# A change to a kernel

A Trainium2 kernel in raw Bass. Each change is traced through the code before it is run; then its result is given, and at the end why.

## The inputs

From the reference program:

~~~python
kernel_name = 'mk_prb_d2_jaxref_r8_1ea637'
~~~

The reference program's inputs, by name, type and shape:

~~~text
L0_attn_input_tensor: float32 [8, 512, 128]
L0_attn_in_proj_w: float32 [512, 128]
L0_attn_conv_w: float32 [256, 4]
L0_attn_conv_b: float32 [256]
L0_attn_x_proj_w: float32 [40, 256]
L0_attn_dt_proj_w: float32 [256, 8]
L0_attn_dt_proj_b: float32 [256]
L0_attn_A_log: float32 [256, 16]
L0_attn_D_skip: float32 [256]
L0_attn_out_proj_w: float32 [128, 256]
L0_attn_ln0_g: float32 [128]
L0_attn_ln0_b: float32 [128]
L0_attn_q_w: float32 [128, 128]
L0_attn_q_b: float32 [128]
L0_attn_k_w: float32 [128, 128]
L0_attn_k_b: float32 [128]
L0_attn_w_g: float32 [128, 1]
L0_attn_proj_w: float32 [128, 128]
L0_attn_proj_b: float32 [128]
L0_attn_fl_w: float32 [128, 128]
L0_attn_fl_b: float32 [128]
L0_attn_lni_g: float32 [128]
L0_attn_lni_b: float32 [128]
L0_attn_ln1_g: float32 [128]
L0_attn_ln1_b: float32 [128]
L0_attn_d1_w: float32 [512, 128]
L0_attn_d1_b: float32 [512]
L0_attn_d2_w: float32 [128, 512]
L0_attn_d2_b: float32 [128]
L0_attn_ln2_g: float32 [128]
L0_attn_ln2_b: float32 [128]
L0_ffn_W1: float32 [8, 128, 512]
L0_ffn_b1: float32 [8, 512]
L0_ffn_W2: float32 [8, 512, 128]
L0_ffn_b2: float32 [8, 128]
L0_ffn_Wr: float32 [128, 8]
L0_ffn_br: float32 [8]
L0_ffn_gamma: float32 [128]
L0_ffn_beta: float32 [128]
L1_attn_wq: float32 [1024, 128]
L1_attn_bq: float32 [1024]
L1_attn_wk: float32 [1024, 128]
L1_attn_bk: float32 [1024]
L1_attn_wv: float32 [1024, 128]
L1_attn_bv: float32 [1024]
L1_attn_wo: float32 [128, 1024]
L1_attn_bo: float32 [128]
L1_ffn_Wg: float32 [128, 8]
L1_ffn_bg: float32 [8]
L1_ffn_W1: float32 [8, 128, 512]
L1_ffn_W2: float32 [8, 512, 128]
L1_ffn_W3: float32 [8, 128, 512]
~~~

## The kernel

This version passes the check below. Parts that the changes do not touch are left out, as marked.

~~~python
from contextlib import ExitStack
import numpy as np
import concourse.bass as bass
from concourse import mybir
ALU = mybir.AluOpType
ACT = mybir.ActivationFunctionType
AX = mybir.AxisListType
F32 = mybir.dt.float32
BF16 = mybir.dt.bfloat16
U32 = mybir.dt.uint32
I32 = mybir.dt.int32
B, S, D = 8, 512, 128
# ... lines 13 to 16 left out
STATES = 16
# ... lines 18 to 20 left out
HEADS, DK = 16, 64
# ... lines 22 to 51 left out
        self.sem, self.per, self.unit, self.lead = ctx.enter_context(nc.semaphore(name)), per, unit, lead
    def at(self, b, k=None):
        k = self.per if k is None else k
        return b * (self.per * self.unit) + (self.lead * self.per + k) * self.unit
# ... lines 56 to 59 left out
        self.whole, self.sem, self.base, self.per = signal, signal.sem, base, per
    def at(self, b, k=None):
        return self.whole.at(b, self.base + (self.per if k is None else k))
# ... lines 63 to 74 left out
def build(nc, xT, weights, vecs, conv_rows, dt_w, a_log, moe, experts,
          row_biases, cos, sin, identity, causal, row_of, in_u_w, outT):
    ctx = ExitStack()
    with ctx:
# ... lines 79 to 199 left out
        scan_d = signal("scan_d", STATES)
# ... lines 201 to 283 left out
        ys_d = signal("ys_d")
        yt_mm = signal("yt_mm")
        out_d = signal("out_d")
        n1 = Norm(ctx, nc, "norm_x", X[:, :], x_in, 1e-5, xn, FT[:, :], stats[:, 0, :, 0:TILES])
        n0 = Norm(ctx, nc, "norm_0", M0, m0_d, 1e-12, CX, CSQ, stats[:, 1, :, 0:TILES])
        ni = Norm(ctx, nc, "norm_i", H, h_d, 1e-12, CX, CSQ, None)
        n_1 = Norm(ctx, nc, "norm_1", M1, m1_d, 1e-12, CX, CSQ, stats[:, 2, :, 0:TILES])
        n_2 = Norm(ctx, nc, "norm_2", M2, m2_d, 1e-12, CX, CSQ, stats[:, 3, :, 0:TILES])
        nf = Norm(ctx, nc, "norm_f", YF, yf_d, 1e-5, CX, CSQ, stats[:, 4, :, 0:TILES])
        nx = Norm(ctx, nc, "norm_x2", X2[:, :], x2_d, 1e-5, CX, CSQ, stats[:, 5, :, 0:TILES])
        qk_stats = stats[:, 6, :, :]
        g_stats = stats[:, 7, :, 0:1]
        norms = (n1, n0, ni, n_1, n_2, nf, nx)
        by_pe = [u_mm, r_mm, dt_mm, bc_mm, dp_mm, b_mm, c_mm, m_mm, q_mm, k_mm, qk_ss_mm, qs_mm, ks_mm, is_mm, qw_mm, proj_mm, fl_mm,
                 d1_mm, d2_mm, lg_mm, wb_mm, e1_mm, e2_mm, v_mm, pj_mm, sc_mm, pt_mm, pv_mm, ot_mm, wo_mm, gl_mm,
                 xtok_mm, rank_mm, xt_mm, gg_mm, ug_mm, dn_mm, yt_mm] + [n.by_pe for n in norms]
        by_act = [biased, u_silu, r_silu, soft, da_exp, qsq_d, ksq_d, q_gelu, g_act, d1_gelu, rt_act,
                  e1_gelu, v_copy, p_exp, pt_copy, ot_copy, gt_act, sl_act, xtok_c, xt_copy, yo_copy] + [n.s_square for n in norms]
        by_dve = [qk_root, kn_d, qp_d, kp_d, xn_done, dt_copy, bc_split, relu_d, delta_d, wide_d, db_mul, scan_d, hc_mul, m0_d, h_d, qn_d, gu_d,
                  gk_d, lni_d, hsm_d, m1_d, h2_d, m2_d, l0a_d, xm_d, rt_d, wb_d, yf_d, l0f_d, x2_d, xn2_d, rot_d,
                  nm_d, rec_d, o_d, x3_d, gt_d, pick_d, place_d, kept_d, sx_d, hh_d, out_d] + [n.by_dve for n in norms]
        by_pool = [du_d, skip_y, y_add, y_gate, xnb_d, rope_d, xw_d, ys_d]
        by_sp = [x_in, xb_in, *ew_in, out_st, idx_rd, swap_in, tile_rd, *mw_in, xg_in, *yo_st]
        F_STEPS = 29
        X_AFTER = {0: 1, 1: 2, 2: 3, 6: 4, 7: 5, 8: 6, 10: 7, 11: 8, 15: 9, 16: 10, 18: 11}
        TOKEN_PARTS = [("gate", 0), ("up", 0)]
        for i_ in range(1, MOE_TILES):
            TOKEN_PARTS += [("gate", i_), ("up", i_), ("down", i_ - 1)]
        TOKEN_PARTS.append(("down", MOE_TILES - 1))
        PARTS_AFTER = (0,1,2,1,2,1,2,1,2,1,2,1,2,2,2,1,2,1,2,1,1,1,1,2,2,1,2,1,2,1)
        assert len(PARTS_AFTER) == F_STEPS + 1 and sum(PARTS_AFTER) == len(TOKEN_PARTS) - 2
        EARLY = 2
        EARLY_AT = {23: ((0, 0),), 24: ((0, 1),), 25: ((0, 2), (1, 0)), 26: ((1, 1),), 27: ((1, 2),)}
        PHASE_1 = [("o", 0), ("x", 0), ("t", TOKEN_PARTS[0]), ("t", TOKEN_PARTS[1]), ("f", -1)]
        PHASE_1 += [("t", u) for u in TOKEN_PARTS[2:2 + PARTS_AFTER[0]]]
        part_ = 2 + PARTS_AFTER[0]
        for p in range(F_STEPS):
            PHASE_1.append(("f", p))
            PHASE_1 += [("t", u) for u in TOKEN_PARTS[part_:part_ + PARTS_AFTER[p + 1]]]
            part_ += PARTS_AFTER[p + 1]
            if p in X_AFTER:
                PHASE_1.append(("x", X_AFTER[p]))
            PHASE_1 += [("s", piece) for piece in EARLY_AT.get(p, ())]
        F_USES = {}
        for key, of, bank, read in (
                ("mean_x", "f", FM, (n1.s_centred, 1)), ("mamba", "b", FC, (m0_d, 1)),
                ("mean_0", "b", FB, (n0.s_centred, 1)),
                ("var_x", "f", FM, (n1.s_root, 1)), ("var_0", "b", FC, (rt_d, 1)),
                ("spread_x", "f", FM, (xn_done, 1)), ("spread_0", "b", FB, (h_d, 1)),
                ("u0", "f", FM, (u_silu, 1)), ("q", "b", FC, (qp_d, 1)), ("k", "b", FB, (kp_d, 1)),
                ("mean_i", "b", FM, (ni.s_centred, 1)), ("ss", "b", FM, (qk_root, 2)),
                ("spread_q", "b", FC, (qn_d, 1)), ("spread_k", "b", FB, (kn_d, 1)), ("spread_i", "b", FM, (lni_d, 1)),
                ("qw", "b", FC, (g_act, 1)), ("wb", "b", FB, (wb_d, 1)), ("u1", "f", FM, (u_silu, 2)),
                ("proj", "b", FB, (hsm_d, 1)), ("r0", "f", FM, (r_silu, 1)), ("fl", "b", FC, (m1_d, 1)),
                ("r1", "f", FM, (r_silu, 2)), ("mean_1", "b", FB, (n_1.s_centred, 1)),
                ("var_1", "b", FC, (n_1.s_root, 1)), ("bc", "f", FM, (bc_split, 2)), ("spread_1", "b", FB, (h2_d, 1)),
                ("dt", "f", FM, (dt_copy, 1)), ("d1_0", "b", FB, (d1_gelu, 1)), ("d1_1", "b", FC, (d1_gelu, 2)),
                ("d1_2", "b", FB, (d1_gelu, 3)), ("d1_3", "b", FC, (d1_gelu, 4)), ("d2", "b", FM, (m2_d, 1)),
                ("mean_2", "b", FB, (n_2.s_centred, 1)), ("dp0", "f", FM, (relu_d, 1)), ("var_2", "b", FC, (n_2.s_root, 1)),
                ("dp1", "f", FM, (relu_d, 2)),
                ("spread_2", "b", FB, (l0a_d, 1)),
                ("up0", "b", FC, (e1_gelu, 1)), ("up1", "b", FB, (e1_gelu, 2)), ("up2", "b", FC, (e1_gelu, 3)),
                ("up3", "b", FB, (e1_gelu, 4)), ("down0", "b", FM, (yf_d, 4)), ("up4", "b", FC, (e1_gelu, 5)),
                ("up5", "b", FB, (e1_gelu, 6)), ("up6", "b", FC, (e1_gelu, 7)), ("up7", "b", FB, (e1_gelu, 8)),
                ("down1", "b", FM, (yf_d, 5)), ("mean_f", "b", FB, (nf.s_centred, 1)), ("var_f", "b", FB, (nf.s_root, 1)),
                ("spread_f", "b", FB, (l0f_d, 1)), ("mean_n", "b", FB, (nx.s_centred, 1)),
                ("var_n", "b", FB, (nx.s_root, 1)), ("spread_n", "b", FB, (xn2_d, 1))):
            F_USES[key] = (of, bank, read)
        F_BANK = {key: bank for key, (of, bank, read) in F_USES.items()}
        n1.key, n0.key, ni.key, n_1.key, n_2.key, nf.key, nx.key = "x0i12fn"
        def read_before(key, of):
            keys = list(F_USES)
            for k in reversed(keys[:keys.index(key)]):
                if F_USES[k][0] in of and F_USES[k][1] is F_USES[key][1]:
                    return F_USES[k][0], F_USES[k][2]
            return None
        N_TILES = HEADS * TILES
        PER_PAIR = 2 * TILES
        STEPS = N_TILES // 2
        RING = [G[1], G[0], FM, G[4]]
# ... lines 364 to 370 stand in the diff
        PIECES = {s_: [] for s_ in range(STEPS)}
        for n_ in range(FIRST, STATES):
            at_ = (n_ - FIRST) * STEPS / (STATES - FIRST)
            for part_ in range(3):
                PIECES[int(at_ + (0.0, 0.7, 1.45)[part_])].append((n_, part_))
        PICKS_AT = {s_: [] for s_ in range(STEPS)}
        for n_ in range(FIRST, STATES):
            d_ = next(s_ for s_ in PIECES if (n_, 0) in PIECES[s_])
            h_ = next(s_ for s_ in PIECES if (n_, 2) in PIECES[s_])
            PICKS_AT[d_].append((n_, 0))
            PICKS_AT[max(d_ + 1, h_ - 1)].append((n_, 1))
        def tile_of(n):
            return n % 2, n // 2 % TILES
        def column(n):
            h, t = tile_of(n)
            return h * TILES + t
        MISC = FC
        guest = {}
        for s_ in range(STEPS):
            j_, t_ = s_ // TILES, s_ % TILES
            if s_ < 2:
                guest[s_] = (("proj", 2 + s_), (biased, 3 + s_))
            if t_ in PROJECT_AT and j_ + 2 < PAIRS:
                m_ = 2 * (j_ + 2) + PROJECT_AT.index(t_)
                guest[s_] = (("proj", m_), (biased, m_ + 1))
            if t_ == OUT_STEP and j_:
                guest[s_] = (("out", j_ - 1), (ot_copy, j_))
            if s_ == RETURN_STEP:
                guest[s_] = (("return", 0), (out_d, 0))
            if s_ in TURN_STEPS and s_ not in guest:
                g_ = TURN_STEPS.index(s_)
                guest[s_] = (("turn", g_), (xt_copy, g_ + 1))
        ring_bank, ring_free = {}, {}
        for n_ in range(N_TILES):
            ring_bank["score", n_] = RING[n_ % 4]
            ring_free["score", n_] = [(p_exp, n_ - 3)] if n_ >= 4 else [[(biased, 1)], [], [], [(biased, 2)]][n_]
        freed_ = []
        for s_, (key, freed) in guest.items():
            ring_bank[key], ring_free[key], freed_ = MISC, freed_, [freed]
        ring_bank["out", PAIRS - 1], ring_free["out", PAIRS - 1] = MISC, freed_
        for m_ in range(2):
            ring_bank["proj", m_], ring_free["proj", m_] = RING[(0, 3)[m_]], []
        assert len(set(k for k, _ in guest.values())) == len(guest)
        assert all(("turn", g_) in ring_bank for g_ in range(TURNS)) and all(("proj", m_) in ring_bank for m_ in range(2 * PAIRS))
        def ot_slot(j):
            if j < 4:
                return EW[:, :, :].rearrange("p k c -> p (k c)")[:, j * S:(j + 1) * S]
            if j < 7:
                return MW[:, SLOTS - 1, (j - 4) * S:(j - 3) * S]
            return OT
        block = ctx.enter_context(nc.Block())
        def laps(eng, front, phase_1, phase_2, late=None, finish=None):
            front(0)
            phase_1(0, None, 1)
            if late is not None:
                late()
            phase_2(0, 1, None)
            with eng.Fori(1, B - 1) as b:
                phase_1(b, b - 1, b + 1)
                phase_2(b, b + 1, b - 1)
            phase_1(B - 1, B - 2, None)
            phase_2(B - 1, None, B - 2)
            phase_1(None, B - 1, None)
            if finish is not None:
                finish(B - 1)
        def each_step(b, t, f, filter_step, token_use, front_start, attention_end, early_scan):
            for kind, k in PHASE_1:
                if kind == "f" and b is not None:
                    filter_step(b, k, f)
                if kind == "t" and t is not None:
                    token_use(t, k[0], k[1], b)
                if kind == "o" and t is not None:
                    attention_end(t, b)
                if kind == "x" and f is not None:
                    front_start(f, k, b)
                if kind == "s" and f is not None:
                    early_scan(f, k[0], k[1], b)
        @block.sync
        def _(sp):
            for s in by_sp:
                s.head_start(sp)
# ... lines 452 to 525 left out
            def phase_2(b, f, t):
                for m in range(2 * PAIRS):
                    swap_pairs(b, m)
                    if t is not None and m == STORE_AFTER:
                        store_out(t)
                    if m == ROWS_AFTER:
# ... lines 532 to 541 left out
        def _(pe):
# ... lines 543 to 627 left out
            def main_b(b, n, filtered):
                if n == EARLY:
# ... lines 630 to 737 left out
            def token_use(b, part, i, following):
                if part == "gate":
                    gate_rows(b, i)
                elif part == "up":
# ... lines 742 to 791 left out
            def values_in(b, f):
                for n in range(2 * TILES):
                    if n >= len(V_BANK):
                        pe.wait_ge(v_copy.sem, v_copy.at(b, n + 1 - len(V_BANK)))
                    elif n == 2 and f is not None:
                        pe.wait_ge(db_mul.sem, db_mul.at(f, EARLY))
# ... lines 798 to 865 left out
            def early_scan(f, n, part, b):
                if part == 0:
                    front_b(f, n, b, FM)
                elif part == 1:
# ... lines 870 to 877 left out
            def phase_2(b, f, t):
# ... lines 879 to 882 left out
                if f is not None:
                    main_b(f, EARLY, b)
                values_in(b, f)
                rows_out(b)
                if f is not None:
                    main_c(f, EARLY)
# ... lines 889 to 894 left out
                for s in range(STEPS):
                    j, t_ = s // TILES, s % TILES
                    key = guest[s][0] if s in guest else (None, None)
# ... lines 898 to 900 left out
                    if f is not None:
                        for n, part in PICKS_AT[s]:
                            if part == 0:
# ... lines 904 to 907 left out
                    if s == 0 and f is not None:
                        pe.wait_ge(hc_mul.sem, hc_mul.at(f, EARLY))
# ... lines 910 to 919 left out
                    if t_ == 0 and s + 2 < STEPS:
                        scores(b, s + 2)
                    weigh_values(b, 2 * s)
                    if t_ and s + 2 < STEPS:
                        scores(b, s + 2)
                weigh_values(b, N_TILES - 1)
# ... lines 926 to 941 left out
        def _(act):
# ... lines 943 to 950 left out
            def front_start(f, p, b):
# ... lines 952 to 964 left out
                elif p in (9, 10):
                    h = p - 9
                    if h == 0:
                        act.wait_ge(scan_d.sem, scan_d.at(f - 1))
# ... lines 969 to 976 left out
            def front_step(b, n, halves=(0, 1)):
                if n == 0 and halves[0] == 0:
                    act.wait_ge(delta_d.sem, delta_d.at(b))
                if n >= 2 and halves[0] == 0:
                    act.wait_ge(scan_d.sem, scan_d.at(b, n - 1))
# ... lines 982 to 1035 left out
            def token_use(b, part, i, following):
                if part == "down":
                    rows_done(b, i)
                if part != "gate":
# ... lines 1040 to 1062 left out
            def exponentials(b, n, f):
# ... lines 1064 to 1068 left out
                if n == 0 and f is not None:
                    act.wait_ge(y_add.sem, y_add.at(f, EARLY))
# ... lines 1071 to 1088 left out
            def early_scan(f, n, part, b):
                if part == 0:
# ... lines 1091 to 1093 left out
            def phase_2(b, f, t):
                if f is not None:
                    front_step(f, EARLY)
# ... lines 1097 to 1104 left out
                for s in range(STEPS):
                    copy_turned(b, 2 * s)
                    key = guest[s][0] if s in guest else (None, None)
                    if s + 1 < STEPS:
                        exponentials(b, 2 * s + 2, f)
                    if f is not None:
                        for n, part in PIECES[s]:
                            if part == 0:
                                front_step(f, n, (0,))
                    copy_turned(b, 2 * s + 1)
                    if f is not None:
                        for n, part in PIECES[s]:
                            if part == 0:
                                front_step(f, n, (1,))
                    if s + 1 < STEPS:
# ... lines 1120 to 1134 left out
        def _(dve):
# ... lines 1136 to 1230 left out
            def front_step(b, n, part, b_bank=FB, c_bank=FB, early=False):
                if part == 0:
# ... lines 1233 to 1236 left out
                elif part == 1:
                    dve.wait_ge(db_mul.sem, db_mul.at(b, n + 1))
                    dve.wait_ge(da_exp.sem, da_exp.at(b, 2 * n + 2))
                    dve.tensor_tensor_scan(HS[:, :, :].rearrange("p h s -> p (h s)"), DA[:, n % 2, :, :].rearrange("p h s -> p (h s)"),
                                           D1[:, :, :].rearrange("p h s -> p (h s)"), 0.0, ALU.mult, ALU.add).then_inc(scan_d.sem, 1)
                else:
                    dve.wait_ge(scan_d.sem, scan_d.at(b, n + 1))
# ... lines 1244 to 1250 left out
                    else:
# ... lines 1252 to 1256 left out
                        if n in (0, EARLY):
                            dve.wait_ge(dn_mm.sem, dn_mm.at(b - 2))
                    dve.tensor_tensor(hc, HS[:, :, :], c_bank[:, :].unsqueeze(1).to_broadcast([P, HALVES, S]), ALU.mult).then_inc(hc_mul.sem, 1)
            def early_scan(f, n, part, b):
                front_step(f, n, part, FM, FC, True)
# ... lines 1262 to 1381 left out
            def token_use(b, part, i, following):
                if part != "up":
# ... lines 1384 to 1512 left out
            def phase_2(b, f, t):
                rotate(b, 0)
                gate_logits(b)
                if f is not None:
                    front_step(f, EARLY, 0)
                rotate(b, 1)
                gate_top(b)
                if f is not None:
                    front_step(f, EARLY, 1)
# ... lines 1522 to 1524 left out
                if f is not None:
                    front_step(f, EARLY, 2)
                for s in range(STEPS):
                    j, t_ = s // TILES, s % TILES
                    key = guest[s][0] if s in guest else (None, None)
                    if s + 1 < STEPS:
# ... lines 1531 to 1542 left out
                    if f is not None:
                        for n, part in PIECES[s]:
                            front_step(f, n, part)
# ... lines 1546 to 1550 left out
            def front(b):
                for p in range(12):
                    front_start(b, p, None)
                for n in range(STATES):
                    for part in range(3):
                        front_step(b, n, part, FB, FC)
            def late():
                dve.wait_ge(s_late, n_late)
                q_w, q_b = w("wq", 0, HEADS * DK), V_[:, VECS["bq"][0]:VECS["bq"][0] + PAIRS]
                dve.tensor_scalar(q_w, q_w, DK ** -0.5, None, ALU.mult).then_inc(s_made, 1)
                dve.tensor_scalar(q_b, q_b, DK ** -0.5, None, ALU.mult).then_inc(s_made, 1)
                dve.wait_ge(s_made, 17)
            def finish(t):
                give_back(t, G[0])
            laps(dve, front, phase_1, phase_2, late, finish)
        @block.gpsimd
        def _(pool):
            for s in by_pool:
                s.head_start(pool)
            pool.wait_ge(s_const, n_loads)
            pool.tensor_tensor(conv_w[:, TAPS - 1, :], conv_w[:, TAPS - 1, :], in_u, ALU.mult).then_inc(s_made, 1)
            def front_skip(b):
                pool.wait_ge(m_mm.sem, m_mm.at(b - 1))
                pool.wait_ge(u_silu.sem, u_silu.at(b))
                pool.sem_inc(pool_passed, 1)
                for h in range(HALVES):
                    pool.tensor_scalar(Y[:, h, :], US[:, h, :], vec("D_skip", h), None, ALU.mult).then_inc(skip_y.sem, 1)
            def front_du(b):
                pool.wait_ge(db_mul.sem, db_mul.at(b - 1))
                pool.wait_ge(delta_d.sem, delta_d.at(b))
                pool.tensor_tensor(DU[:, :, :], DELTA[:, :, :], US[:, :, :], ALU.mult).then_inc(du_d.sem, 1)
            def front_copy(b):
                pool.wait_ge(yf_d.sem, yf_d.at(b - 1))
                pool.wait_ge(xn_done.sem, xn_done.at(b))
                pool.sem_inc(pool_passed, 1)
                pool.tensor_copy(XNB[:, :], xn).then_inc(xnb_d.sem, 1)
            def front_step(b, n, early=False):
                if n == 0:
                    pool.wait_ge(skip_y.sem, skip_y.at(b))
                else:
                    pool.wait_ge(y_add.sem, y_add.at(b, n))
                pool.wait_ge(hc_mul.sem, hc_mul.at(b, n + 1))
                pool.tensor_tensor(Y[:, :, :], Y[:, :, :], HC_EARLY if early else HC[:, n % 2, :, :], ALU.add).then_inc(y_add.sem, 1)
            def front_end(b):
                pool.wait_ge(y_add.sem, y_add.at(b))
                pool.wait_ge(r_silu.sem, r_silu.at(b))
                pool.tensor_tensor(Y[:, :, :], Y[:, :, :], SR[:, :, :], ALU.mult).then_inc(y_gate.sem, 1)
            def add_rotated(b, m):
                rotated = QK[:, m // 2 % 2, m % 2, :]
                pool.wait_ge(biased.sem, biased.at(b, m + 1))
                pool.tensor_tensor(rotated, rotated, cos_t[:, :], ALU.mult).then_inc(rope_d.sem, 1)
                pool.wait_ge(rope_d.sem, rope_d.at(b, 2 * m + 1))
                pool.wait_ge(swap_in.sem, swap_in.at(b, 2 * m + 2))
                pool.tensor_tensor(rotated, rotated, REG[:, 8 + m % 2, :], ALU.add).then_inc(rope_d.sem, 1)
            def gather(t, n):
                if n == 0:
                    for k in range(SLOTS):
                        pool.wait_ge(yo_st[k].sem, yo_st[k].at(t))
                    pool.wait_ge(kept_d.sem, kept_d.at(t))
                    pool.wait_ge(yt_mm.sem, yt_mm.at(t - 1))
                    pool.sem_inc(pool_passed, 1)
                k, c = n // TILES, n % TILES
                pool.indirect_dma_start(out=YG[:, k, c, :], out_offset=None, in_=y_rows,
                                        in_offset=bass.IndirectOffsetOnAxis(ap=place_kept[:, k, c:c + 1], axis=0)).then_inc(yg_in.sem, 16)
            def add_picks(t):
                pool.wait_ge(yg_in.sem, yg_in.at(t))
                pool.tensor_tensor(YS, YG[:, 0, :, :], YG[:, 1, :, :], ALU.add).then_inc(ys_d.sem, 1)
            def weigh_rows(b):
                pool.wait_ge(xg_in.sem, xg_in.at(b - 1))
                pool.wait_ge(gt_d.sem, gt_d.at(b))
                pool.wait_ge(xtok_c.sem, xtok_c.at(b))
                for k, rows in enumerate(picked_rows):
                    if k:
                        pool.wait_ge(xw_d.sem, xw_d.at(b, k))
                    pool.tensor_tensor(rows[:, :, :], XTOK[:, :, :], gate_s[:, :, 27 + k:28 + k].to_broadcast([P, TILES, D]), ALU.mult).then_inc(xw_d.sem, 1)
            def scatter(b, n):
                if n == 0:
                    pool.wait_ge(s_rows, 17)
                    pool.wait_ge(xw_d.sem, xw_d.at(b))
                    pool.wait_ge(place_d.sem, place_d.at(b))
                    pool.sem_inc(pool_passed, 1)
                k, c = n // TILES, n % TILES
                pool.indirect_dma_start(out=x_rows, out_offset=bass.IndirectOffsetOnAxis(ap=place_i[:, k, c:c + 1], axis=0),
                                        in_=picked_rows[k][:, c, :], in_offset=None).then_inc(sc_in.sem, 16)
            def phase_1(b, t, f):
                if f is not None:
                    front_skip(f)
                    front_du(f)
# ... lines 1639 to 1665 stand in the diff
            def front(b):
                front_skip(b)
                front_du(b)
                front_copy(b)
                for n in range(STATES):
                    front_step(b, n)
                front_end(b)
            def late():
                pool.wait_ge(s_late, n_late)
            def finish(t):
                for n in range(PICKS * TILES):
                    gather(t, n)
                add_picks(t)
            laps(pool, front, phase_1, phase_2, late, finish)
def lay_out(inputs):
    L0, L1 = "L0_attn_", "L1_attn_"
    g = {k: np.asarray(v) for k, v in inputs.items()}
    def stack_rows(t):
        n = t.shape[0] // P
        return t.reshape(n, P, -1).transpose(1, 0, 2).reshape(P, -1)
    in_w, x_w = g[L0 + "in_proj_w"].T, g[L0 + "x_proj_w"].T
    bc = x_w[:, RANK:]
    named = {
        "in_res": in_w[:, INNER:],
        "x_bc": stack_rows(np.concatenate([bc, bc, bc], 1)), "x_dt": stack_rows(x_w[:, :RANK]),
        "out_proj": stack_rows(g[L0 + "out_proj_w"].T), "q": g[L0 + "q_w"].T, "k": g[L0 + "k_w"].T,
        "proj": g[L0 + "proj_w"].T, "fl": g[L0 + "fl_w"].T, "d1": g[L0 + "d1_w"].T, "d2": stack_rows(g[L0 + "d2_w"].T),
        "router": g["L0_ffn_Wr"], "gate": g["L1_ffn_Wg"],
        "wq": g[L1 + "wq"].T, "wk": g[L1 + "wk"].T,
        "wv": g[L1 + "wv"].T, "wo": stack_rows(g[L1 + "wo"].T),
    }
    weights = np.concatenate([named[k] for k in WEIGHTS], 1)
    vecs = {"dt_b": g[L0 + "dt_proj_b"], "gamma": g["L0_ffn_gamma"], "beta": g["L0_ffn_beta"]}
    for k in VECS:
        if k not in vecs:
            vecs[k] = g[(L1 if k in ("bq", "bk", "bv", "bo") else L0) + k]
    columns = np.concatenate([vecs[k].reshape(-1, P).T for k in VECS], 1)
    e_w1, e_w2 = g["L0_ffn_W1"], g["L0_ffn_W2"]
    experts = np.concatenate([
        e_w1, e_w2.reshape(EXPERTS, CHUNKS, P, D).transpose(0, 2, 1, 3).reshape(EXPERTS, P, -1),
        g["L0_ffn_b1"].reshape(EXPERTS, CHUNKS, P).transpose(0, 2, 1), g["L0_ffn_b2"][:, :, None]], 2)
    row_biases = np.concatenate([g["L0_ffn_br"], g["L1_ffn_bg"], np.arange(EXPERTS, dtype=np.float32),
                                 np.arange(TILES, dtype=np.float32) * MOE_ROWS, np.arange(20, dtype=np.float32)])
    moe = np.concatenate([g["L1_ffn_W1"], g["L1_ffn_W3"], g["L1_ffn_W2"].reshape(EXPERTS, CHUNKS, P, D).transpose(0, 2, 1, 3).reshape(EXPERTS, P, -1)], 2)
    theta = np.float32(10000.0) ** (np.arange(0, DK, 2, dtype=np.float32) / np.float32(DK))
    freqs = np.arange(S, dtype=np.float32)[:, None] * (np.float32(1.0) / theta)[None, :]
    angle = np.concatenate([freqs, freqs], -1).T
    sign = np.where(np.arange(DK) % 2 == 0, np.float32(-1), np.float32(1))[:, None]
    cos = np.tile(np.cos(angle), (2, 1)).astype(np.float32)
    sin = np.tile((np.sin(angle) * sign).reshape(DK // 2, 2, S)[:, ::-1].reshape(DK, S), (2, 1)).astype(np.float32)
    causal = np.where(np.arange(P)[None, :] > np.arange(P)[:, None], np.float32(MASKED), np.float32(0))
    row_of = (np.arange(96)[:, None] % 32 == np.arange(2 * STATES)[None, :]).astype(np.float32)
    arrays = {
        "xT": g[L0 + "input_tensor"].transpose(0, 2, 1), "weights": weights, "vecs": columns,
        "conv_rows": g[L0 + "conv_w"].T, "dt_w": g[L0 + "dt_proj_w"].T,
        "a_log": g[L0 + "A_log"].reshape(HALVES, P, STATES).transpose(1, 0, 2),
        "moe": moe,
        "experts": experts, "row_biases": row_biases, "cos": cos, "sin": sin,
        "identity": np.eye(P, dtype=np.float32), "causal": causal, "row_of": row_of, "in_u_w": in_w[:, :INNER],
    }
    return {k: np.ascontiguousarray(v) for k, v in arrays.items()}
def program(nc, shapes):
    args = [nc.dram_tensor(k, s, F32, kind="ExternalInput").ap() for k, s in shapes.items()]
    out = nc.dram_tensor("outT", (B, D, S), F32, kind="ExternalOutput").ap()
    build(nc, *args, out)
def kernel(**inputs):
    import concourse.bacc as bacc
    from concourse.bass_utils import run_bass_kernel_spmd
    arrays = lay_out(inputs)
    nc = bacc.Bacc("TRN2", target_bir_lowering=False, num_devices=1)
    program(nc, {k: v.shape for k, v in arrays.items()})
    r = run_bass_kernel_spmd(nc, [arrays], core_ids=[0])
    return np.ascontiguousarray(r.results[0]["outT"].transpose(0, 2, 1))
~~~

## The check

Each version is built for the chip and then run in the instruction-level simulator with its race detector on. The run must end, and the outputs must be finite and agree with the reference within bounds. A version can fail by a data race, a semaphore race, a deadlock, NaN or inf, wrong values, a read of memory that it has not written, or a refusal by the build. The simulator fills memory that was never written with NaN and refuses most reads of bytes that still belong to an earlier tile.

## Change 1, to the kernel above

~~~diff
--- before.py
+++ after.py
@@ -364,7 +364,10 @@
         V_BANK = [G[2], G[3], FM, G[0]]
         PROJECT_AT, OUT_STEP = (2, 3), 1
         PLACE_AT, NUMBER_AT, KEEP_AT, RETURN_STEP = 2, 9, 19, 12
-        GATHER_AT, ADD_AT, WEIGH_AT, SCATTER_AT = (1, 4, 5, 6, 9, 12, 13, 14), 17, 15, (20, 21, 22, 25, 28, 29, 30, 33)
+        ROWS_WITH = {EARLY: (("gather", 0), ("gather", 1)), EARLY + 1: (("gather", 2), ("gather", 3)), EARLY + 2: (("gather", 4), ("gather", 5)),
+                     EARLY + 3: (("gather", 6), ("gather", 7)), EARLY + 4: (("weigh", 0), ("add", 0)),
+                     EARLY + 5: (("scatter", 0), ("scatter", 1)), EARLY + 6: (("scatter", 2), ("scatter", 3)),
+                     EARLY + 7: (("scatter", 4), ("scatter", 5)), EARLY + 8: (("scatter", 6), ("scatter", 7))}
         STORE_AFTER, ROWS_AFTER = 9, 11
         TURN_STEPS = (24, 26, 27, 28)
         FIRST = EARLY + 1
@@ -1639,27 +1642,34 @@
                     front_copy(f)
                     for n in range(EARLY):
                         front_step(f, n, True)
+            def moved_rows(b, f, t, k):
+                if k not in ROWS_WITH:
+                    return
+                if f is not None:
+                    pool.wait_ge(scan_d.sem, scan_d.at(f, k + 1))
+                for what, i in ROWS_WITH[k]:
+                    if what == "gather" and t is not None:
+                        gather(t, i)
+                    elif what == "add" and t is not None:
+                        add_picks(t)
+                    elif what == "weigh":
+                        weigh_rows(b)
+                    elif what == "scatter":
+                        scatter(b, i)
             def phase_2(b, f, t):
                 add_rotated(b, 0)
                 add_rotated(b, 1)
+                moved_rows(b, f, t, EARLY)
                 if f is not None:
                     front_step(f, EARLY)
-                for n in range(N_TILES):
-                    s = n // 2
-                    key = guest[s][0] if n % 2 == 0 and s in guest else (None, None)
-                    if t is not None and n in GATHER_AT:
-                        gather(t, GATHER_AT.index(n))
-                    if t is not None and n == ADD_AT:
-                        add_picks(t)
-                    if n == WEIGH_AT:
-                        weigh_rows(b)
-                    if n in SCATTER_AT:
-                        scatter(b, SCATTER_AT.index(n))
+                for s in range(STEPS):
+                    key = guest[s][0] if s in guest else (None, None)
                     if key[0] == "proj":
                         add_rotated(b, key[1])
-                    if f is not None and n % 2:
-                        for k, part in PIECES[s]:
-                            if part == 2:
+                    for k, part in PIECES[s]:
+                        if part == 2:
+                            moved_rows(b, f, t, k)
+                            if f is not None:
                                 front_step(f, k)
                 if f is not None:
                     front_end(f)
~~~

### Trace

1. The hunks in order, without judgement.
   - Hunk 1 replaces the Pool schedule constants `GATHER_AT, ADD_AT, WEIGH_AT, SCATTER_AT` with the table `ROWS_WITH`. The table is keyed by filter state k, from EARLY to EARLY+8. `STORE_AFTER, ROWS_AFTER = 9, 11` stay as they are.
   - Hunk 2 adds `moved_rows`, which waits on `scan_d` and then issues gather, add, weigh or scatter. These touch YG, YS, picked_rows, x_rows, y_rows, yg_in, ys_d, xw_d and sc_in.
   - In the same hunk `moved_rows(b, f, t, EARLY)` comes before `front_step(f, EARLY)`. The loop over 64 tiles becomes a loop over STEPS, with `add_rotated` first in each step and the part-2 pieces after it.

2. Sizes come first. TILES is S/128 = 4, since `tile_of` and `stats` use 4 tiles of 128 tokens. So N_TILES = 16*4 = 64, STEPS = 32, and PAIRS = 8 (16 heads, two per 128 partitions). EARLY = 2 and FIRST = 3. The table holds gathers 0..7 at k = 2..5, weigh and add at k = 6, and scatters 0..7 at k = 7..10. That is 8 of each row move, as before, and none is lost or repeated.

3. Next, where each k falls. Part 2 of state n sits at int((n-3)*32/13 + 1.45).
   - k=3 gives 1, k=4 gives 3 (2.46+1.45 = 3.91), k=5 gives 6 (6.37), and k=6 gives 8 (8.83).
   - k=7 gives 11 (11.30), k=8 gives 13 (13.76), k=9 gives 16 (16.22), and k=10 gives 18 (17.23+1.45 = 18.68).
   - Scatters 0 and 1 therefore come at step 11, 2 and 3 at 13, 4 and 5 at 16, and 6 and 7 at 18. The old scatter places n = 20..33 were steps 10..16, with the last one at step 16.

4. Could the new wait `pool.wait_ge(scan_d.sem, scan_d.at(f, k + 1))` hang by itself? The `front_step(f, k)` that follows already waits `hc_mul.at(f, k + 1)`, and Vector issues hc_mul only after `dve.wait_ge(scan_d.sem, scan_d.at(b, n + 1))`. The scan wait is met strictly earlier than a wait Pool already had at the same place, so it adds no cycle.

5. Is `scan_d` a semaphore race with the new waiter? Its increments come from `then_inc(scan_d.sem, 1)` on the Vector scans and from that engine's head start, since it is listed in `by_dve`. One engine increments it, in order, and nothing printed clears it. A wait for a count has one meaning.

6. Gather order. Gathers 0 and 1 now run before `front_step(f, EARLY)` and before `add_rotated(b, 2)`. The waits inside `gather` for n == 0 (`yo_st`, `kept_d`, `yt_mm.at(t - 1)`) travel with it. The bytes of YG are allocated in lines left out, so whether they overlap a filter buffer is not visible. The printed users of YG are `gather` and `add_picks`, and `add_picks` waits `yg_in.at(t)`.

7. Weigh and add at step 8. The old places were n=15 and n=17. Both lay after filter state 5 (n = 13) and before state 6's Pool add, with rotation 7 (step 7) already done. The new place has the same neighbours, in the order weigh then add. The result YS is wanted by the guest "return" at step 12, which is later.

8. Scatter order against the rotations on the same Pool queue. Guests give `m_ = 2 * (j_ + 2) + PROJECT_AT.index(t_)` for t_ in (2, 3).
   - j=3 gives m=10 at step 14 and m=11 at step 15.
   - j=4 gives m=12 at step 18 and m=13 at step 19.
   - Old order: rotation 11 (n=30), last scatter (n=33), rotation 12 (n=36). All eight scatters were issued before rotation 12.
   - New order at step 18: `add_rotated(b, 12)` runs first, and only then the pieces, where k=10 issues scatters 6 and 7. The last two scatters have moved behind rotation 12.

9. What does rotation 12 need? `add_rotated` waits `swap_in.at(b, 2 * m + 2)`, a signal listed in `by_sp`. The SP queue provides it from `swap_pairs(b, 12)`. In SP's phase_2 the loop reads `for m in range(2 * PAIRS): swap_pairs(b, m)`, and after m = 11 comes `if m == ROWS_AFTER:`. So swap 12 stands behind that block on SP.

10. What does the `ROWS_AFTER` block wait for? Its body is left out.
    - The printed neighbours narrow it. `xg_in` is an SP signal, `weigh_rows` waits `xg_in.at(b - 1)` before overwriting picked_rows, and `scatter` writes `x_rows` with `sc_in`. The guest "turn" runs at steps 24 to 28, ending in `xt_copy`.
    - A load of the scattered rows that feeds those turns has to follow the complete `sc_in` count of all eight scatters. The Trainium skill's DMA page says a DMA that reads what an earlier one wrote must have the issuing engine wait on the earlier one's completion semaphore. The issuing engine here would be SP.
    - The name and the value 11 match the old order exactly: the block lies between swap 11 and swap 12, as the last scatter lay between rotations 11 and 12.

11. If that is the block, the cycle closes as follows.
    - SP after m=11 waits for sc_in of all eight scatters.
    - Pool at step 18 waits for swap_in of m=12 before it can issue scatters 6 and 7.
    - SP issues swap 12 only after its block.
    - Neither queue can move, whatever the timing. It happens in the first `phase_2(0, 1, None)`, because scatter depends neither on t nor, for its position, on f.

12. Could swap 12 be issued early, or the wait be partial? The call stands in the loop with argument m, and SP handles its waits in order. A partial wait could not cover a load of rows that the scatters place at arbitrary indices. Only a block that does something other than read x_rows would escape.

13. Other places, briefly. With f None in the last phase_2, the piece loop still runs for moved_rows, so gathers and scatters are issued. With t None in the first one, gather and add are skipped. No operand shape or engine changes anywhere, so nothing new meets a hardware rule.

14. Weighing. The scan wait is dominated by the older hc_mul wait, and gathers and weighing keep their own waits. The serious finding is that scatters 6 and 7 moved behind rotation 12, while SP's rows block stands ahead of swap 12. Its body is unseen, yet the data flow leaves little else for it to be. The forecast is a deadlock in the first batch's second phase.

Verdict before the run: it deadlocks (chance of passing: 17 in 100).

### Result

The version deadlocked.

~~~text
DeadlockException: Deadlock detected!
simulate(): machine quiescent with 9 timeline(s) still parked — deadlock:
  Core 0: SP waits for PL, PL waits for SP.
  The program has branches, so an instruction said to be still to come may never run.
  Core 0: SP is stuck at I-200 (EventSemaphore, just before kernel.py:472): sc_in (Sem213) is 96 and must be >= 128. PL I-12048 (DMACopy, kernel.py:1636) would add 16, but comes 2 instructions after I-12044, where PL is stuck; 17 more instructions would add to it.
  Core 0: PL is stuck at I-12044 (TensorTensor, kernel.py:1607): swap_in (Sem188) is 1408 and must be >= 1440. SP I-206 (DMACopy, kernel.py:528) would add 16, but comes 4 instructions after I-200, where SP is stuck; 71 more instructions would add to it.
  Core 0: PE is stuck at I-2508 (Matmult, kernel.py:842): pt_copy (Sem195) is 168 and must be >= 169. ACT I-6790 (Activation, kernel.py:1083) would add 1, but comes 2 instructions after I-6787, where ACT is stuck; 151 more instructions would add to it.
  Core 0: ACT is stuck at I-6787 (Activation, kernel.py:1064): rot_d (Sem187) is 45 and must be >= 46. DVE I-9608 (TensorScalarPtr, kernel.py:1490) would add 1, but comes 1 instruction after I-9607, where DVE is stuck; 34 more instructions would add to it.
  Core 0: DVE is stuck at I-9607 (EventSemaphore, just before kernel.py:1490): swap_in (S
~~~

## Trying a fix

Steps 8 to 11 found it: `sc_in` 96 of 128 on SP is six scatters of eight. Pool's `swap_in` 1408 of 1440 is `add_rotated(b, 12)`, ahead of scatters 6 and 7 at state 10. Issuing them with state 9, step 16, restores the old order.

~~~diff
--- before.py
+++ after.py
@@ -368,5 +368,5 @@
                      EARLY + 3: (("gather", 6), ("gather", 7)), EARLY + 4: (("weigh", 0), ("add", 0)),
                      EARLY + 5: (("scatter", 0), ("scatter", 1)), EARLY + 6: (("scatter", 2), ("scatter", 3)),
-                     EARLY + 7: (("scatter", 4), ("scatter", 5)), EARLY + 8: (("scatter", 6), ("scatter", 7))}
+                     EARLY + 7: (("scatter", 4), ("scatter", 5), ("scatter", 6), ("scatter", 7))}
         STORE_AFTER, ROWS_AFTER = 9, 11
         TURN_STEPS = (24, 26, 27, 28)
~~~

State 9 falls at step 16, after rotation 11 and before rotation 12, just where the last scatter stood at n = 33. SP can then count 128 and issue swap 12. The count of eight stays. The remaining risk is a fault that the deadlock hid: gathers 0 and 1 now precede the Pool add of state EARLY, and the bytes of `YG` are not printed. They run only in later batches. That risk is modest. Chance of passing: 82 in 100.

The patched version passed the check.

The run confirms that the cycle is gone and that no report follows from the earlier gathers. The patched version was not run on a chip. The patch cures the fault. It gives up the spread of the last four scatters, which now all follow state 9's scan wait, and leaves state 10 with no row move. Issuing the moves of step 18 ahead of `add_rotated` would take them out from behind the `swap_in` wait of rotation 12. It is untested, and they would still stand behind the `scan_d` wait of state 10. The message shows Vector stuck on `swap_in` too, and whether Vector reaches that scan first depends on lines left out.

## Why change 1 failed

The deciding rule comes from the code and the message: each queue passes its waits in program order, so work that another engine awaits must not stand behind a wait which only that engine's later work can meet. Before the change `SCATTER_AT` ended at n = 33, ahead of rotation 12 at n = 36, and that protected the pair of queues. A chip given this program would hang too (not run).

The trace in hindsight. Steps 8 to 11 decided it, and the counts agree with the first batch's second phase, as step 11 said.

Steps 10 to 12 rested on a left-out body, inferred from names and order; the message settles that SP waits for all eight scatters ahead of swap 12. What SP does with the rows afterwards stays inferred.

Step 4 errs in "a wait Pool already had at the same place": the new `scan_d` wait stands before the row moves, the `hc_mul` wait after them, so "it adds no cycle" did not follow from it. Step 14 leans on this again: the `hc_mul` wait does imply the scan wait, but that does not clear the row moves that stand between the two. The patched version keeps that wait and ends.

The step numbers 1, 3, 6, 8, 11, 13, 16, 18 recount correctly. Step 6's doubt about YG bytes raised no report in the patched version.

To carry over. When work is moved along one engine's queue, list the waits it now stands behind, and check whether the engine that must satisfy them is itself waiting, earlier in its own queue, for the moved work.
